# A change to a kernel

A Trainium2 kernel in raw Bass. Each change is traced through the code before it is run; then its result is given, and at the end why.

## The inputs

From the reference program:

~~~python
kernel_name = 'mk_seq_postln_d1_jaxref_r4_19c1e3'
~~~

The reference program's inputs, by name, type and shape:

~~~text
L0_attn_x: float32 [4, 1024, 512]
L0_attn_w_qkv: float32 [512, 6144]
L0_attn_w_o: float32 [2048, 512]
L0_ffn_router_w: float32 [32, 512]
L0_ffn_e_bias: float32 [32]
L0_ffn_W_gate: float32 [32, 512, 256]
L0_ffn_W_up: float32 [32, 512, 256]
L0_ffn_W_down: float32 [32, 256, 512]
L0_ffn_shared_gate: float32 [512, 512]
L0_ffn_shared_up: float32 [512, 512]
L0_ffn_shared_down: float32 [512, 512]
~~~

## The kernel

This version passes the check below. Parts that the changes do not touch are left out, as marked.

~~~python
from contextlib import ExitStack
import concourse.bass as bass
from concourse import mybir
F32 = mybir.dt.float32
F32R = mybir.dt.float32r
U32 = mybir.dt.uint32
BF16 = mybir.dt.bfloat16
ALU = mybir.AluOpType
ACT = mybir.ActivationFunctionType
AX_X = mybir.AxisListType.X
P = 128
NB = 512
HI, LO = 0, 1
# ... lines 14 to 17 left out
    def wait_ge(self, sem, value):
        if not (isinstance(value, int) and value <= 0):
            self.eng.wait_ge(sem, value)
class Chain:
    def __init__(self, eng, sem):
        self.eng, self.sem, self.n = eng, sem, 0
    def then(self, ins):
        ins.then_inc(self.sem, 1)
        self.n += 1
# ... lines 27 to 31 left out
    def step(self, ins):
        self.then(ins)
        self.settle()
RSQRT_SEED = 0x5F3759DF
NEWTON = 3
def ln_rsqrt(dve, link, eps, var, v, g, a, times=1.0):
# ... lines 38 to 41 left out
        link.step(dve.scalar_tensor_tensor(out=a, in0=g, scalar=-0.5, in1=g, op0=ALU.mult, op1=ALU.mult))
        link.step(dve.tensor_tensor(a, a, v, ALU.mult))
        link.step(dve.scalar_tensor_tensor(out=g, in0=a, scalar=1.5, in1=g, op0=ALU.add, op1=ALU.mult))
KEPT = []
class Norm1:
    def __init__(self, nc, ctx, D):
        self.stack = ExitStack()
        KEPT.append(self)
class Handover:
    def __init__(self, nc, ctx, E, D, I, C_SLOTS):
        self.c_slots = C_SLOTS
# ... lines 53 to 59 stand in the diff
    calls = KEPT.pop()
    with calls.stack as ctx:
# ... lines 62 to 68 stand in the diff
    H = w_o.shape[0] // DH
    M = B * H
    C = D // P
    T = S // P
    HALVES = S // NB
    PAIRS = M // 2
    PB = H // 2
    SCALE = float(DH) ** -0.5
    Q, K, V = range(3)
    G = 3 * HALVES
    assert T == 8 and HALVES == 2 and PB == T and C == 4
    N = B * S
    E = router_wT.shape[1]
    I = shared_w[0].shape[1]
    IE = weights[0].shape[2]
    KC, IC, EC = D // P, I // P, IE // P
    TT = NB // P
# ... lines 86 to 97 stand in the diff
    LATE = (1, 3, 5)
    PARTS_OF = {0: 0, 2: 1, 4: 0, 6: 1, 7: 0, 1: 0, 3: 1, 5: 0}
    ROWS_OF = {0: (2, 0), 1: (0, 0), 2: (1, 0), 3: (0, 1), 4: (2, 1), 5: (0, 2)}
    TURN_ORDER = tuple((c, False) for c in range(TURNS)) + tuple((c, True) for c in LATE)
# ... lines 102 to 105 left out
    def sb(name, shape, dt=F32, of=ctx):
        return of.enter_context(nc.sbuf_tensor(name, shape, dt))
    def sem(name):
        return ctx.enter_context(nc.semaphore(name))
    def rounded(tile):
        return tile.bitcast(F32)
    def as_rows(tile):
        return tile.rearrange("p (j d) -> p j d", j=TT)
    xt = sb("xt", [P, 2, 2, C, S], F32R)
# ... lines 115 to 121 stand in the diff
    before = sb("before", [P, P], BF16)
    every = sb("every", [P, P], BF16)
    iota_e = sb("iota_e", [P, E])
# ... lines 125 to 132 stand in the diff
    small = sb("small", [P, 3, TT])
# ... lines 134 to 144 stand in the diff
        cs = sb("cs", [P, 2, S], F32R, of=own_ctx)
        w_sb = sb("w_sb", [P, 2, 3, C, DH], F32R, of=own_ctx)
        wo_raw = sb("wo_raw", [P, 2, D], of=own_ctx)
        wo_sb = sb("wo_sb", [P, 2, 2, D], F32R, of=own_ctx)
        v_sb = sb("v_sb", [P, 2, S], of=own_ctx)
        val2 = sb("val2", [P, 2, 2, S], F32R, of=own_ctx)
        ones = sb("ones", [P, P], F32R, of=own_ctx)
# ... lines 152 to 161 left out
    parts = xt[:, 1].rearrange("p a c s -> p (a c s)").rearrange("p (q a k t) -> p q a k t", q=2, a=2, k=KC)
    wd_sb = parts[:, 1].rearrange("p a k t -> p (a k t)")\
        .rearrange("p (q a k d) -> p q a k d", q=2, a=2, k=EC)
    hb = qk[:, 0].rearrange("p r a s -> p (r a s)").rearrange("p (a k t) -> p a k t", a=2, k=IC)
    s_down = qk[:, 1].rearrange("p r a s -> p (r a s)").rearrange("p (a k i) -> p a k i", a=2, k=KC)
    sg = raws[:, 0:2 * NB].rearrange("p (f t) -> p f t", f=2)
# ... lines 168 to 179 stand in the diff
    o_shift = sb("o_shift", [P, TURNS, TT])
    o_mv = sb("o_mv", [P, TURNS, TT, 2])
# ... lines 182 to 192 stand in the diff
    pair_hi = sb("pair_hi", [P, TT * NG, 2])
    pair_lo = sb("pair_lo", [P, TT * NG, 2])
# ... lines 195 to 199 left out
    gi = sb("gi", [P, TT, 8], U32)
    g_hot = sb("g_hot", [P, TT, TKG, NG])
    g_mask = sb("g_mask", [P, TT, NG])
    masked = sb("masked", [P, TT, E])
# ... lines 204 to 219 stand in the diff
    p_o = psum[:, 6:8]
# ... lines 221 to 226 stand in the diff
    in_w = [sem(f"in_w{r}") for r in range(3)]
# ... lines 228 to 234 left out
    act_w, act_wo, act_x = sem("act_w"), sem("act_wo"), sem("act_x")
# ... lines 236 to 248 stand in the diff
    act_q, dve_st, act_ln = sem("act_q"), sem("dve_st"), sem("act_ln")
    pe_t, act_t, dve_t = sem("pe_t"), sem("act_t"), sem("dve_t")
    pe_r, dve_l, act_r = sem("pe_r"), sem("dve_l"), sem("act_r")
    dve_w, pe_c, dve_e = sem("dve_w"), sem("pe_c"), sem("dve_e")
# ... lines 253 to 256 left out
    in_ex = [[sem(f"in_ex{q}{h}") for h in range(2)] for q in range(2)]
    dve_who = sem("dve_who")
# ... lines 259 to 261 left out
    act_eh, dve_eh, pe_ey, act_ey = sem("act_eh"), sem("dve_eh"), sem("pe_ey"), sem("act_ey")
    in_late = [sem(f"in_late{q}") for q in range(2)]
    in_o = [sem(f"in_o{q}") for q in range(len(out_rows))]
    out_o = [sem(f"out_o{q}") for q in range(len(out_rows))]
    dve_o, act_o = sem("dve_o"), sem("act_o")
    def xt_part(par, part, c, at, size):
        whole = xt[:].rearrange("p a h c t -> p (a h c t)")
        return whole[:, bass.ds(par * (2 * C * S) + at + (part * C * S + c * S), size)]
    w_dram = w_qkv.rearrange("(c p) (r h f) -> p r h c f", p=P, r=3, f=DH)
    wo_dram = w_o.rearrange("(h p) d -> p h d", p=P)
# ... lines 272 to 277 stand in the diff
    def rows_of(dram, c):
        return dram.rearrange("(c j p) d -> c p j d", p=P, j=TT)[c]
# ... lines 280 to 283 left out
    def share(c):
# ... lines 285 to 292 stand in the diff
            [rows_c[:].rearrange("p j d -> p (j d)"), y_sb[:, 0:TT].rearrange("p j d -> p (j d)")][q - 2]
        return flat.rearrange("p (r k i) -> p r k i", r=2, k=KC)
    def down_of(e):
        q = e % RING
        flat = raw_own[:, q, GU:] if q < 2 else \
            [xT_flat[:, 0:EC * D], y_sb[:, TT:TT + EC].rearrange("p j d -> p (j d)")][q - 2]
# ... lines 299 to 327 left out
    def _(sp):
# ... lines 329 to 373 left out
        def load_rows(c):
            q, k = ROWS_OF[c]
            sp.dma_start(rows_buf[q], rows_of(x2, c)).then_inc(in_rows[q], 16)
        def store_x(c):
            on_sp.wait_ge(act_ln, TT * (c + 1))
            sp.dma_start(rows_of(x2, c), shared_rows(c)).then_inc(out_x[c - 6], 16)
        def store_a(c):
            on_sp.wait_ge(dve_a, TT * (share(c) + 1))
            sp.dma_start(rows_of(acc, c), shared_rows(c)).then_inc(out_a[c if c >= 6 else ROWS_OF[c][0]], 16)
# ... lines 383 to 392 left out
        def load_late(c):
# ... lines 394 to 401 left out
            sp.dma_start(x2_late[i % 2], rows_of(x2, c)).then_inc(in_late[i % 2], 16)
        def load_o(c):
            q = OUT_BUF[c]
            on_sp.wait_ge(out_o[q], 16 * OUT_USE[c])
            sp.dma_start(out_rows[q], rows_of(acc, c)).then_inc(in_o[q], 16)
        def store_o(c, tiles=range(TT)):
# ... lines 408 to 410 left out
            at = slice(tiles[0], tiles[-1] + 1)
            sp.dma_start(rows_of(out_v, c)[:, at], out_rows[q][:, at]).then_inc(out_o[q], 16)
# ... lines 413 to 416 left out
        load_w(1, 1)
# ... lines 418 to 425 stand in the diff
            with sp.Fori(2, PB - 1) as k:
# ... lines 427 to 439 left out
        sp.dma_start(r_raw[:], router_wT.rearrange("(k p) e -> p k e", p=P)).then_inc(in_r, 16)
        for h in range(2):
            two = slice(2 * h, 2 * h + 2)
            sp.dma_start(s_raw[:, two], shared_w[2].rearrange("(k p) i -> p k i", p=P)[:, two]).then_inc(in_d[h], 16)
# ... lines 444 to 458 left out
        sp.wait_ge(out_a[2], 32)
# ... lines 460 to 470 stand in the diff
        for e in range(RING - 1, E):
            load_expert(e)
        load_late(1)
        load_late(3)
# ... lines 475 to 480 stand in the diff
        load_late(5)
# ... lines 482 to 494 left out
    def _(pool):
        on_pool = Since(pool)
        def lo_w(m, r):
            on_pool.wait_ge(act_w, 3 * m + r + 1)
            pool.tensor_tensor(w_sb[:, LO, r], w_raw[:, r], rounded(w_sb[:, HI, r]), ALU.subtract)\
                .then_inc(pool_w, 1)
        def lo_wo(m, r):
            on_pool.wait_ge(act_wo, m + 1)
            pool.tensor_tensor(wo_sb[:, r, LO], wo_raw[:, r], rounded(wo_sb[:, r, HI]), ALU.subtract)\
                .then_inc(pool_wo, 1)
        def lo_x(k):
            on_pool.wait_ge(act_x, k + 1)
            par, at = x_piece(k)
            for c in range(C):
                ins = pool.tensor_tensor(xt_part(par, LO, c, at, P), x_raw[:, c],
                                         rounded(xt_part(par, HI, c, at, P)), ALU.subtract)
            ins.then_inc(pool_x, 1)
        def pair(i):
            for s in range(2):
# ... lines 514 to 524 left out
                if not is_last(i):
# ... lines 526 to 546 stand in the diff
                           pattern=[[-1, P]], channel_multiplier=1).then_inc(pool_c, 1)
        pool.affine_select(out=before[:], in_=every[:], compare_op=ALU.is_gt, fill=0.0, base=0,
                           pattern=[[1, P]], channel_multiplier=-1).then_inc(pool_c, 1)
# ... lines 550 to 557 stand in the diff
                lo_w(m, r)
# ... lines 559 to 561 left out
        for h in range(2):
            two = slice(2 * h, 2 * h + 2)
# ... lines 564 to 581 stand in the diff
        for q, times in ((1, 1), (2, 2), (6, 1), (7, 1)):
            pool.wait_ge(out_a[q], 16 * times)
        for e in range(E):
            if e + 4 < E:
                gather(e + 4)
            add(e)
    @block.scalar
    def _(act):
        on_act = Since(act)
# ... lines 591 to 602 left out
        def write_x(c, tiles=range(TT)):
            on_act.wait_ge(dve_st, c + 1)
            for j in tiles:
                at = (c % 2) * TT + j
                act.activation(y_sb[:, at], y_sb[:, at], ACT.Identity, bias=n_shift[:, c % 2, j:j + 1],
                               scale=n_scale[:, c % 2, j:j + 1]).then_inc(act_ln, 1)
        def hi_t(c, j, late=False):
            t = t_index(c, late)
            on_act.wait_ge(pe_t, TT * t + j + 1)
            if split(c, late):
# ... lines 613 to 617 left out
                elif j == 0:
                    on_act.wait_ge(pe_f, IC * {7: 3, 1: 5}.get(c, n - 1))
                to = parts[:, PARTS_OF[c], HI, :, cols(j)]
            else:
                if j == 0:
                    on_act.wait_ge(pe_o, T * PAIRS)
                    on_act.wait_ge(pe_r, c - 1)
# ... lines 625 to 631 stand in the diff
            else:
                on_act.wait_ge(pe_r, c + 1)
                act.activation(prob[:], p_r[:, :, 0], ACT.Sigmoid).then_inc(act_r, 1)
        def sigmoid(n, f):
            on_act.wait_ge(pe_f, IC * n + f + 1)
            if n == 0 and f == 0:
                on_act.wait_ge(pool_w, 3 * M)
            on_act.wait_ge(dve_f1, IC * n + f - 1)
            act.activation(sg[:, f % 2], p_f(f % 2, 0), ACT.Sigmoid).then_inc(act_f, 1)
        def hi_hidden(n, f):
            on_act.wait_ge(dve_f, IC * n + f + 1)
# ... lines 643 to 646 left out
            act.copy(hb[:, HI, f], hf[:, f % 2]).then_inc(act_h, 1)
# ... lines 648 to 650 left out
        def hi_down(e):
            on_act.wait_ge(in_ew[e % RING][2], 16 * (e // RING + 1))
            on_act.wait_ge(pe_ey, 2 * (e - 1))
            act.copy(wd_sb[:, e % 2, HI], down_of(e)).then_inc(act_wd, 1)
        def copy_x(e):
            for b in range(2):
                on_act.wait_ge(pe_et, 2 * e + b + 1)
# ... lines 658 to 663 stand in the diff
            act.activation(esg[:, e % 2], expert_hidden(e, 0), ACT.Sigmoid).then_inc(act_ef, 1)
        def hi_h(e):
            on_act.wait_ge(dve_ef, e + 1)
            on_act.wait_ge(pe_ey, 2 * (e - 1))
            act.copy(ehb[:, e % 2, HI], ehf[:, e % 2]).then_inc(act_eh, 1)
        def weigh_e(e, h):
# ... lines 670 to 676 stand in the diff
            on_act.wait_ge(dve_o, i + 1 + (c == 5 and tiles[0] == 2))
            for j in tiles:
                act.activation(out_rows[q][:, j], out_rows[q][:, j], ACT.Identity,
                               bias=o_shift[:, i, j:j + 1], scale=o_scale[:, i, j:j + 1]).then_inc(act_o, 1)
        def hi_w(m, r):
            on_act.wait_ge(in_w[r], 16 * (m + 1))
            on_act.wait_ge(pe_g, G * (m - 1) + 2 * r + 2)
            act.copy(w_sb[:, HI, r], w_raw[:, r]).then_inc(act_w, 1)
        def hi_wo(m, r, i):
            on_act.wait_ge(in_wo[r], 16 * i)
            on_act.wait_ge(pe_o, T * (i - 1))
            act.copy(wo_sb[:, r, HI], wo_raw[:, r]).then_inc(act_wo, 1)
        def hi_x(k, heads):
            on_act.wait_ge(in_x, 16 * (k - T + 1))
            on_act.wait_ge(pe_g, G * heads)
            par, at = x_piece(k)
            for c in range(C):
                ins = act.copy(xt_part(par, HI, c, at, P), x_raw[:, c])
            ins.then_inc(act_x, 1)
        def hi_g(m, par, g):
# ... lines 697 to 699 left out
            if r == V:
                if g == 4:
                    on_act.wait_ge(dve_v, 2 * (m - 1))
                act.copy(v_sb[:, par, at], p_g[:, g % 2]).then_inc(act_g, 1)
            else:
                if g == 0:
                    on_act.wait_ge(pe_s, T * (m - 1))
                act.activation(qk[:, par, r, HI, at], p_g[:, g % 2], ACT.Copy,
                               scale=SCALE if r == Q else 1.0).then_inc(act_g, 1)
        def hi_cs(m):
            on_act.wait_ge(dve_p, T * (m + 1))
            on_act.wait_ge(pe_cs, 2 * m)
            act.copy(cs[:, HI], colsum[:]).then_inc(act_cs, 1)
        def hi_val(m, r, i):
            on_act.wait_ge(dve_v, 2 * (m + 1))
            on_act.wait_ge(pe_o, T * (i - 1))
            act.copy(val2[:, r, HI], val[:, r]).then_inc(act_val, 1)
# ... lines 717 to 827 left out
        for f in range(IC):
            hidden(4, f)
        on_act.wait_ge(pe_f, IC * 4)
# ... lines 831 to 837 stand in the diff
        for e in range(E):
# ... lines 839 to 883 left out
    def _(dve):
        on_dve = Since(dve)
        tt, ts, stt = dve.tensor_tensor, dve.tensor_scalar, dve.scalar_tensor_tensor
        ro = Chain(dve, ro_c)
# ... lines 888 to 904 left out
        def scale_o(first, turns=1, tiles=range(TT)):
# ... lines 906 to 909 left out
            stt(out=o_shift[:, i, at], in0=o_mv[:, i, at, 0], scalar=-1.0, in1=o_scale[:, i, at],
                op0=ALU.mult, op1=ALU.mult).then_inc(dve_o, turns)
        def lo_t(c, j, late=False):
# ... lines 913 to 915 left out
            tt(two[:, LO], tile_t(t, j), rounded(two[:, HI]), ALU.subtract).then_inc(dve_t, 1)
        def add_logits(c):
            on_dve.wait_ge(pe_r, c + 1)
            on_dve.wait_ge(act_r, c)
            dve.tensor_reduce(logit[:], p_r.rearrange("p t a e -> p t e a"), AX_X, ALU.add).then_inc(dve_l, 1)
# ... lines 921 to 938 left out
        def choose_experts(c):
# ... lines 940 to 942 left out
            ro.then(tt(masked[:].rearrange("p t (g i) -> p (t g) i", i=GE),
                       sc[:].rearrange("p t (g i) -> p (t g) i", i=GE),
                       g_mask[:].rearrange("p t g -> p (t g)").unsqueeze(2).to_broadcast([P, TT * NG, GE]),
                       ALU.mult))
            ro.settle_idle(spare[:])
            for j in range(TT):
                ro.then(dve.max(e8[:, j], masked[:, j]))
            ro.settle_idle(spare[:])
            for j in range(TT):
# ... lines 952 to 988 stand in the diff
            if n == 0 and f == 0:
                on_dve.wait_ge(pool_x, T * (B + 1))
            tt(hf[:, f % 2], sg[:, f % 2], p_f(f % 2, 0), ALU.mult).then_inc(dve_f1, 1)
            on_dve.wait_ge(dve_f1, IC * n + f + 1)
            tt(hf[:, f % 2], hf[:, f % 2], p_f(f % 2, 1), ALU.mult).then_inc(dve_f, 1)
        def lo_hidden(n, f):
            on_dve.wait_ge(act_h, IC * n + f + 1)
            tt(hb[:, LO, f], hf[:, f % 2], rounded(hb[:, HI, f]), ALU.subtract).then_inc(dve_h, 1)
        def add_shared(u, j):
# ... lines 998 to 1002 left out
            else:
                rows = shared_rows(u)
                if u >= 6:
                    on_dve.wait_ge(out_x[u - 6], 16)
            tt(rows[:, j], rows[:, j], p_f(j // 2, j % 2), ALU.add).then_inc(dve_a, 1)
        def lo_down(e):
            on_dve.wait_ge(act_wd, e + 1)
            tt(wd_sb[:, e % 2, LO], down_of(e), rounded(wd_sb[:, e % 2, HI]), ALU.subtract).then_inc(dve_wd, 1)
        def times_e(e):
            on_dve.wait_ge(act_ef, e + 1)
            on_dve.wait_ge(act_eh, e - 1)
            tt(ehf[:, e % 2], esg[:, e % 2], expert_hidden(e, 0), ALU.mult).then_inc(dve_ef1, 1)
            on_dve.wait_ge(dve_ef1, e + 1)
            on_dve.wait_ge(pe_ef, 2 * (e + 1))
            tt(ehf[:, e % 2], ehf[:, e % 2], expert_hidden(e, 1), ALU.mult).then_inc(dve_ef, 1)
        def lo_h(e):
            on_dve.wait_ge(act_eh, e + 1)
            tt(ehb[:, e % 2, LO], ehf[:, e % 2], rounded(ehb[:, e % 2, HI]), ALU.subtract).then_inc(dve_eh, 1)
# ... lines 1021 to 1128 left out
        lo_hidden(0, 2)
        for j in range(6, 8):
            add_y(PAIRS, j)
        dve.wait_ge(act_s, 1)
# ... lines 1133 to 1139 stand in the diff
        lo_t(2, 1)
        choose_groups(0)
# ... lines 1142 to 1153 left out
        weigh(1)
        for n, u in enumerate(EARLY[1:3], 1):
# ... lines 1156 to 1161 stand in the diff
            times(n, 1)
# ... lines 1163 to 1168 stand in the diff
            lo_t(u + 2, 1)
            choose_groups(u + 1)
            times(n, 3)
            choose_experts(u + 1)
            lo_hidden(n, 3)
            lo_t(u + 2, 2)
            lo_t(u + 2, 3)
# ... lines 1176 to 1181 stand in the diff
        choose_groups(6)
        times(3, 0)
# ... lines 1184 to 1186 left out
        lo_hidden(3, 0)
        choose_experts(6)
        times(3, 1)
        lo_t(7, 2)
        lo_t(7, 3)
# ... lines 1192 to 1197 stand in the diff
        choose_groups(7)
        times(3, 3)
        choose_experts(7)
        lo_hidden(3, 3)
# ... lines 1202 to 1215 stand in the diff
            lo_down(e)
            times_e(e)
# ... lines 1218 to 1274 left out
    def _(pe):
        on_pe = Since(pe)
        def turn(c, j, late=False):
# ... lines 1278 to 1285 left out
            else:
                q, k = ROWS_OF[c]
# ... lines 1288 to 1294 stand in the diff
                on_pe.wait_ge(act_e, T * M)
            elif t == TURNS and j < 2:
# ... lines 1297 to 1303 left out
            for k in range(KC):
                ins = pe.transpose(tile_t(t, j)[:, k], rows[:, j, cols(k)], ident[:])
            ins.then_inc(pe_t, 1)
        def logits(c):
            if c == 0:
                on_pe.wait_ge(dve_y, T * PAIRS)
                on_pe.wait_ge(dve_s, 1)
            else:
                if split(c - 1, False):
                    on_pe.wait_ge(dve_l, share(c - 1) + 1)
                else:
                    on_pe.wait_ge(act_r, c)
            if split(c, False):
                on_pe.wait_ge(dve_t, TT * (share(c) + 1))
                x = parts[:, PARTS_OF[c]]
                for j in range(TT):
                    for k in range(KC):
                        pe.matmul(p_r[:, j], x[:, HI, k, cols(j)], r_sb[:, k], start=(k == 0), stop=False)
                        ins = pe.matmul(p_r[:, j, 0], x[:, LO, k, cols(j)], r_sb[:, k, HI], start=False,
                                        stop=(k == KC - 1))
            else:
                on_pe.wait_ge(act_t, TT * (c + 1))
                for j in range(TT):
                    for k in range(KC):
                        ins = pe.matmul(p_r[:, j, 0], xT_plain[:, k, cols(j)], r_raw[:, k],
# ... lines 1329 to 1336 stand in the diff
                if j < TT:
                    terms += [(before, j, k) for k in range(TOPK)]
# ... lines 1339 to 1344 stand in the diff
                on_pe.wait_ge(dve_t, TT * (n + 1))
                if n == 0 and f == 0:
                    on_pe.wait_ge(pool_x, T * (B + 1))
                elif n == 0 and f == 1:
                    on_pe.wait_ge(act_e, T * M - 1)
                elif f >= 2:
                    on_pe.wait_ge(dve_f, IC * n + f - 1)
                elif n == len(EARLY):
                    on_pe.wait_ge(dve_ef, E - 1 + f)
                else:
                    on_pe.wait_ge(dve_a, TT * (n - 1) + 2 * f + 2)
            for i in of:
                r, k, (a, b) = i // (KC * len(PASSES)), i // len(PASSES) % KC, PASSES[i % len(PASSES)]
                at = slice(r * I + f * P, r * I + f * P + P)
                ins = pe.matmul(p_f(f % 2, r), s_gu[:, a, k, at], parts[:, PARTS_OF[u], b, k],
                                start=(k == 0 and (a, b) == PASSES[0]),
                                stop=(k == KC - 1 and (a, b) == PASSES[-1]))
            if of[-1] == 2 * KC * len(PASSES) - 1:
                ins.then_inc(pe_f, 1)
        def down_part(j, chunks):
            for k in chunks:
                for a, b in PASSES:
                    ins = pe.matmul(p_f(j // 2, j % 2), hb[:, a, k, cols(j)], s_down[:, b, k],
                                    start=(k == 0 and (a, b) == PASSES[0]),
                                    stop=(k == IC - 1 and (a, b) == PASSES[-1]))
            if k == IC - 1:
                ins.then_inc(pe_d, 1)
        def down(n):
            if n == 0:
                on_pe.wait_ge(pool_s, 2)
            on_pe.wait_ge(dve_h, IC * (n + 1) - 1)
            for j in range(TT):
                if j == 2:
                    on_pe.wait_ge(dve_f, IC * (n + 1))
                down_part(j, range(IC - 1))
            on_pe.wait_ge(dve_h, IC * (n + 1))
            for j in range(TT):
                down_part(j, [IC - 1])
        def transposes(e):
            for h in range(2):
                on_pe.wait_ge(in_ex[e % 2][h], 16 * (e // 2 + 1))
            for b in range(2):
                on_pe.wait_ge(act_et, 2 * (e - 1) + b + 1)
                for k in range(2 * b, 2 * b + 2):
                    for h in range(2):
                        at = (k % 2) * C_SLOTS + h * HALF
                        ins = pe.transpose(p_t[:, b, at:at + HALF], xg[:, e % 2, h, k * P:k * P + P],
                                           ident[0:HALF, 0:HALF])
                ins.then_inc(pe_et, 1)
        def expert_gate_up(e):
# ... lines 1395 to 1398 left out
            for r in range(2):
                on_pe.wait_ge(in_ew[e % RING][r], 16 * (e // RING + 1))
                for ic in range(EC):
                    for k in range(KC):
                        ins = pe.matmul(expert_hidden(e, r)[:, ic * C_SLOTS:(ic + 1) * C_SLOTS],
# ... lines 1404 to 1406 left out
        def expert_down(e):
            on_pe.wait_ge(dve_wd, e + 1)
            on_pe.wait_ge(dve_eh, e + 1)
            for h in range(2):
                on_pe.wait_ge(act_ey, 2 * (e - 1) + h + 1)
                for ic in range(EC):
                    at = ic * C_SLOTS + h * HALF
                    for a, b in PASSES:
                        ins = pe.matmul(psum[0:HALF, 6 + h], ehb[:, e % 2, a, at:at + HALF], wd_sb[:, e % 2, b, ic],
# ... lines 1416 to 1418 left out
        def project(m, par, g, batch_par):
# ... lines 1420 to 1424 left out
            for c in range(C):
                for a, b in PASSES:
                    ins = pe.matmul(p_g[:, g % 2], w_sb[:, a, r, c],
# ... lines 1428 to 1431 left out
        def scores(n, par, t):
# ... lines 1433 to 1436 left out
            for a, b in PASSES:
                for half in range(HALVES):
                    keys = slice(half * NB, half * NB + NB)
                    ins = pe.matmul(p_s[:, t % 2, keys], qk[:, par, Q, a, at], qk[:, par, K, b, keys],
                                    start=((a, b) == PASSES[0]), stop=((a, b) == PASSES[-1]))
            ins.then_inc(pe_s, 1)
        def spread(m):
            on_pe.wait_ge(dve_cs, m + 1)
            for half in range(HALVES):
                at = slice(half * NB, half * NB + NB)
                for part in (HI, LO):
                    ins = pe.matmul(p_o[:, half], ones[:], cs[:, part, at],
                                    start=(part == HI), stop=(part == LO))
                ins.then_inc(pe_cs, 1)
        def out_tile(i, j):
# ... lines 1452 to 1456 left out
            for r in range(2):
                for a, b in PASSES:
                    ins = pe.matmul(p_o[:, j % 2], val2[:, r, a, at], wo_sb[:, r, b],
# ... lines 1460 to 1514 left out
        logits(1)
# ... lines 1516 to 1518 left out
        count(0)
# ... lines 1520 to 1532 stand in the diff
            turn(u + 2, 1)
            gate_up(n, 3)
# ... lines 1535 to 1540 stand in the diff
        turn(7, 0)
        turn(7, 1)
        gate_up(3, 1)
# ... lines 1544 to 1559 stand in the diff
        for e in range(E):
# ... lines 1561 to 1593 left out
def build(nc, x, xT, w_qkv, w_o, router_wT, e_bias, w_gate, w_up, w_down, gate_T, up_T, down_T, out):
    B, S, D = x.shape
    N, E = B * S, w_gate.shape[0]
    a, b = N_EXPERTS_FACTOR
    c_slots = -(-a * N // (b * E))
    def scratch(name, shape):
        return nc.dram_tensor(name, shape, F32, kind="Internal").ap()
    y, x2, acc = (scratch(n, (N, D)) for n in ("y_rows", "x2_rows", "acc_rows"))
    table = scratch("slot_table", (E * c_slots, 2))
    weights = (w_gate, w_up, w_down)
    with ExitStack() as ctx:
        norm1 = Norm1(nc, ctx, x.shape[2])
# ... lines 1606 to 1637 left out
    args.append(nc.dram_tensor("out_rows", x.shape, F32, kind="ExternalOutput").ap())
# ... lines 1639 to 1641 left out
~~~

## The check

Each version is built for the chip and then run in the instruction-level simulator with its race detector on. The run must end, and the outputs must be finite and agree with the reference within bounds. A version can fail by a data race, a semaphore race, a deadlock, NaN or inf, wrong values, a read of memory that it has not written, or a refusal by the build. The simulator fills memory that was never written with NaN and refuses most reads of bytes that still belong to an earlier tile.

## Change 1, to the kernel above

~~~diff
--- before.py
+++ after.py
@@ -53,7 +53,7 @@
 def attention(nc, norm1, x, xT, w_qkv, w_o, y):
     norm1.attention = (x, xT, w_qkv, w_o)
 def route_and_share(nc, norm1, ready, y, router_wT, e_bias, gate_T, up_T, down_T, weights, x2, acc, table, C_SLOTS):
-    norm1.routing = (router_wT, e_bias, (gate_T, up_T, down_T), x2, table)
+    norm1.routing = (router_wT, e_bias, (gate_T, up_T, down_T))
 def experts(nc, ready, weights, x2, acc, C_SLOTS):
     KEPT[-1].experts = (weights, C_SLOTS)
 def last_norm(nc, acc, out):
@@ -62,7 +62,7 @@
         layer(nc, ctx, calls, acc, out)
 def layer(nc, ctx, calls, acc, out):
     x, xT, w_qkv, w_o = calls.attention
-    router_wT, e_bias, shared_w, x2, table = calls.routing
+    router_wT, e_bias, shared_w = calls.routing
     weights, C_SLOTS = calls.experts
     B, S, D = x.shape
     DH = 128
@@ -86,12 +86,10 @@
     TURNS = N // NB
     TOPK, NG, TKG, GE, ROUTED = 4, 8, 3, E // 8, 2.5
     HALF = C_SLOTS // 2
-    COLS = 2 * E
-    NOBODY = 2.0 * N
+    NOBODY = 2 * N
     RING = 4
     GU = 2 * KC * IE
     WORDS = GU + EC * D
-    UNDER_WAY = 2
     EPS = 1e-5
     assert KC == 4 and IC == 4 and EC == 2 and GE == 4 and TURNS == 8 and 2 * I == S
     EARLY = (0, 2, 4, 6, 7)
@@ -115,7 +113,7 @@
     qk = sb("qk", [P, 2, 2, 2, S], F32R)
     raws = sb("raws", [P, 4 * NB])
     y_sb = sb("y_sb", [P, T, D])
-    rows_a = sb("rows_a", [P, TT, D])
+    rows_a_own = sb("rows_a", [P, TT * D + 4 * E])
     rows_b = sb("rows_b", [P, TT, D])
     rows_c = sb("rows_c", [P, TT, D])
     ident = sb("ident", [P, P])
@@ -125,8 +123,6 @@
     iota_g = sb("iota_g", [P, NG])
     bias = sb("bias", [P, E])
     taken = sb("taken", [P, E])
-    token = sb("token", [P, TT, TOPK])
-    empty = sb("empty", [P, COLS * HALF // P, 2])
     bn = sb("bn", [P, TT, 6])
     n_mean = sb("n_mean", [P, 2, TT])
     n_square = sb("n_square", [P, 2, TT])
@@ -134,11 +130,12 @@
     spare = sb("spare", [P, 1])
     n_scale = sb("n_scale", [P, 2, TT])
     n_shift = sb("n_shift", [P, 2, TT])
-    aligned = sb("aligned", [P, 104])
+    aligned = sb("aligned", [P, 72])
+    rows_a = as_rows(rows_a_own[:, 0:TT * D])
     by_two = lambda tile: tile.rearrange("p j d -> p (j d)").rearrange("p (a s) -> p a s", a=2)
     w_raw = raws[:, 0:3 * C * DH].rearrange("p (r c f) -> p r c f", r=3, c=C)
     x_raw = raws[:, 3 * C * DH:4 * C * DH].rearrange("p (c t) -> p c t", c=C)
-    ex = by_two(rows_a[:])
+    ex = by_two(rows_a)
     val = by_two(rows_b[:])
     with ExitStack() as own_ctx:
         colsum = sb("colsum", [P, S], of=own_ctx)
@@ -168,12 +165,21 @@
     hf = raws[:, 2 * NB:4 * NB].rearrange("p (f t) -> p f t", f=2)
     raw_own = sb("raw_own", [P, 2, WORDS])
     xT_flat = sb("xT_flat", [P, TT * D])
+    exT = sb("exT", [P, 2, KC, C_SLOTS])
+    with ExitStack() as table_ctx:
+        place_hot = sb("place_hot", [P, TT * TOPK, C_SLOTS], BF16, of=table_ctx)
+        named_hot = sb("named_hot", [P, TT * TOPK, 2, E], BF16, of=table_ctx)
+        dense = sb("dense", [P, 2, TT, E], of=table_ctx)
+        tmp = sb("tmp", [P, TT, TOPK, E], of=table_ctx)
     ehb = sb("ehb", [P, 2, 2, EC * C_SLOTS], F32R)
-    exT = sb("exT", [P, 2, KC, C_SLOTS])
     esg = sb("esg", [P, 2, EC * C_SLOTS])
     ehf = sb("ehf", [P, 2, EC * C_SLOTS])
-    slots = sb("slots", [HALF, 2 * E, 2])
-    who = sb("who", [HALF, 2 * E], U32)
+    found = sb("found", [HALF, 2, 2, E])
+    named = sb("named", [HALF, 2, 2, E])
+    who = sb("who", [HALF, 2, E], U32)
+    slot_w = sb("slot_w", [HALF, E, 2])
+    iota_s = sb("iota_s", [P, C_SLOTS])
+    names = sb("names", [P, TURNS * TT * TOPK, 2])
     r_raw = sb("r_raw", [P, KC, E])
     r_sb = sb("r_sb", [P, KC, 2, E], F32R)
     o_scale = sb("o_scale", [P, TURNS, TT])
@@ -182,11 +188,11 @@
     o_small = sb("o_small", [P, 2, TURNS, TT])
     s_raw = raw_own[:, 0, 0:KC * I].rearrange("p (k i) -> p k i", k=KC)
     xT_plain = xT_flat[:].rearrange("p (k t) -> p k t", k=KC)
-    rows_buf = [rows_a[:], rows_b[:], rows_c[:]]
-    xg = rows_a[0:HALF].rearrange("p (q h) d -> p q h d", q=2)
+    rows_buf = [rows_a, rows_b[:], rows_c[:]]
+    xg = rows_a_own[0:HALF].rearrange("p (q h d) -> p q h d", q=2, h=2)
     yo = rows_b[0:HALF].rearrange("p (q h) d -> p q h d", q=2)
     x2_late = [as_rows(raw_own[:, q, 0:TT * D]) for q in range(2)]
-    out_rows = [rows_c[:], y_sb[:, 0:TT], as_rows(xT_flat[:]), rows_a[:], rows_b[:], y_sb[:, TT:2 * TT]]
+    out_rows = [rows_c[:], y_sb[:, 0:TT], as_rows(xT_flat[:]), rows_a, rows_b[:], y_sb[:, TT:2 * TT]]
     logit = sb("logit", [P, TT, E])
     prob = sb("prob", [P, TT, E])
     sc = sb("sc", [P, TT, E])
@@ -204,16 +210,11 @@
     e8 = sb("e8", [P, TT, 8])
     ei = sb("ei", [P, TT, 8], U32)
     hot = sb("hot", [P, TT, TOPK, E], BF16)
-    tmp = sb("tmp", [P, TT, TOPK, E])
-    wk = sb("wk", [P, TT, TOPK])
+    mask = sb("mask", [P, TT, E])
     wsum = sb("wsum", [P, TT])
     winv = sb("winv", [P, TT])
     pos = sb("pos", [P, TT, E])
     pos_k = sb("pos_k", [P, TT, TOPK])
-    second = sb("second", [P, TT, TOPK])
-    column = sb("column", [P, TT, TOPK])
-    slot = sb("slot", [P, 2, TT, TOPK], U32)
-    entry = sb("entry", [P, 2, TT, TOPK, 2])
     psum = ctx.enter_context(nc.psum_tensor("banks", [P, 8, NB], F32))
     p_s = psum[:, 0:4].rearrange("p (a h) t -> p a (h t)", a=2)
     p_g = psum[:, 4:6]
@@ -221,6 +222,7 @@
     p_t = psum[:, 2:4]
     p_r = psum[:, 6, 0:TT * 2 * E].rearrange("p (t a e) -> p t a e", t=TT, a=2)
     p_c = psum[:, 7]
+    p_k = psum[0:HALF, 7, (TT + 1) * E:(TT + 1) * E + 4 * E].rearrange("p (h v e) -> p h v e", h=2, v=2)
     p_y = psum[:, 6:8]
     def p_f(b, r):
         return psum[:, (4, 0)[b] + r]
@@ -236,13 +238,12 @@
     dve_m, dve_r, dve_p, dve_g = sem("dve_m"), sem("dve_r"), sem("dve_p"), sem("dve_g")
     dve_cs, dve_v, dve_val, dve_y, dve_1 = sem("dve_cs"), sem("dve_v"), sem("dve_val"), sem("dve_y"), sem("dve_1")
     pool_w, pool_wo, pool_x = sem("pool_w"), sem("pool_wo"), sem("pool_x")
-    in_r, in_b, out_e = sem("in_r"), sem("in_b"), sem("out_e")
+    in_r, in_b, out_w = sem("in_r"), sem("in_b"), [sem(f"out_w{q}") for q in range(2)]
     in_d = [sem(f"in_d{h}") for h in range(2)]
     in_rows = [sem(f"in_rows{q}") for q in range(3)]
     out_x = [sem(f"out_x{q}") for q in range(2)]
     out_a = {q: sem(f"out_a{q}") for q in (1, 2, 6, 7)}
-    out_t = [sem(f"out_t{q}") for q in range(UNDER_WAY)]
-    in_t = sem("in_t")
+    pool_k, pe_k, dve_k, act_wt = sem("pool_k"), sem("pe_k"), sem("dve_k"), sem("act_wt")
     act_s, dve_s, pool_s = sem("act_s"), sem("dve_s"), sem("pool_s")
     pool_i, pool_c = sem("pool_i"), sem("pool_c")
     ro_c, ln_c = sem("ro_c"), sem("ln_c")
@@ -272,6 +273,8 @@
     xT_dram = xT.rearrange("(c p) (n t) -> p n c t", p=P, t=P)
     gu_dram = [shared_w[r].rearrange("(c p) (n t) -> p n c t", p=P, t=P) for r in range(2)]
     x_rows = x.rearrange("b (j p) d -> p b j d", p=P)
+    x2_wide = nc.dram_tensor("x2_wide", (N, D + E), F32, kind="Internal").ap()
+    x2, weights_of = x2_wide[:, 0:D], x2_wide[:, D:D + E]
     x2_rows = x2.rearrange("(b j p) d -> p b j d", p=P, j=T)
     acc_rows = acc.rearrange("(b j p) d -> p b j d", p=P, j=T)
     out_v = out.rearrange("b s d -> (b s) d")
@@ -285,8 +288,6 @@
         return SHARE_ORDER.index(c)
     def shared_rows(c):
         return y_sb[:, (c - 6) * TT:(c - 5) * TT] if c >= 6 else rows_buf[ROWS_OF[c][0]]
-    def scattered(q, n):
-        return (n - q + UNDER_WAY - 1) // UNDER_WAY
     def gate_up_of(e):
         q = e % RING
         flat = raw_own[:, q, 0:GU] if q < 2 else \
@@ -418,8 +419,6 @@
         for j in range(T):
             load_y(0, j)
         sp.dma_start(bias[:], e_bias.partition_broadcast(P)).then_inc(in_b, 16)
-        sp.wait_ge(pool_c, 2)
-        sp.dma_start(table.rearrange("(p n) w -> p n w", p=P), empty[:]).then_inc(out_e, 16)
         for b in range(B - 1):
             pair(b, 0)
             pair(b, 1)
@@ -460,11 +459,6 @@
         sp.wait_ge(pe_r, 6)
         load_expert(2)
         store_a(6)
-        for q in range(2):
-            sp.wait_ge(out_x[q], 16)
-        for q in range(UNDER_WAY):
-            sp.wait_ge(out_t[q], 16 * scattered(q, TURNS * TT * TOPK))
-        sp.dma_start(slots[:], table.rearrange("(p n) w -> p n w", p=HALF)).then_inc(in_t, 16)
         store_a(7)
         for q in (6, 7):
             sp.wait_ge(out_a[q], 16)
@@ -475,6 +469,7 @@
         for h in range(2):
             sp.wait_ge(out_ey[h], 16 * E)
         sp.wait_ge(pe_ef, 2 * E)
+        sp.wait_ge(act_wt, E)
         sp.wait_ge(act_wd, E)
         sp.wait_ge(dve_wd, E)
         load_o(0)
@@ -526,21 +521,21 @@
                     lo_w(n + 2, V)
         def gather(e):
             on_pool.wait_ge(pe_et, 2 * (e - 1))
+            on_pool.wait_ge(act_wt, e - 1)
             for h in range(2):
-                pool.indirect_dma_start(xg[:, e % 2, h], None, x2,
-                                        bass.IndirectOffsetOnAxis(who[:, 2 * e + h:2 * e + h + 1], 0),
+                pool.indirect_dma_start(xg[:, e % 2, h], None, x2_wide,
+                                        bass.IndirectOffsetOnAxis(who[:, h, e:e + 1], 0),
                                         bounds_check=N - 1, oob_is_err=False).then_inc(in_ex[e % 2][h], 16)
         def add(e):
             for h in range(2):
                 on_pool.wait_ge(act_ey, 2 * e + h + 1)
                 for g in range(2):
                     on_pool.wait_ge(out_ey[g], 16 * e)
-                pool.indirect_dma_start(acc, bass.IndirectOffsetOnAxis(who[:, 2 * e + h:2 * e + h + 1], 0),
+                pool.indirect_dma_start(acc, bass.IndirectOffsetOnAxis(who[:, h, e:e + 1], 0),
                                         yo[:, e % 2, h], None, bounds_check=N - 1, oob_is_err=False,
                                         compute_op=ALU.add).then_inc(out_ey[h], 16)
         pool.memset(ident[:], 0.0).then_inc(pool_i, 1)
         pool.memset(every[:], 1.0).then_inc(pool_i, 1)
-        pool.memset(empty[:], NOBODY).then_inc(pool_c, 1)
         pool.memset(taken[:], 0.0).then_inc(pool_c, 1)
         pool.wait_ge(pool_i, 2)
         pool.affine_select(out=ident[:], in_=ident[:], compare_op=ALU.not_equal, fill=1.0, base=0,
@@ -550,8 +545,6 @@
         pool.iota(iota_e[:], [[1, E]], base=0, channel_multiplier=0,
                   allow_small_or_imprecise_dtypes=True).then_inc(pool_c, 1)
         pool.iota(iota_g[:], [[1, NG]], base=0, channel_multiplier=0,
-                  allow_small_or_imprecise_dtypes=True).then_inc(pool_c, 1)
-        pool.iota(token[:], [[P, TT], [0, TOPK]], base=-NB, channel_multiplier=1,
                   allow_small_or_imprecise_dtypes=True).then_inc(pool_c, 1)
         for m in range(2):
             for r in range(3):
@@ -564,18 +557,20 @@
             pool.wait_ge(act_s, 2 + h)
             pool.tensor_tensor(s_down[:, LO, two], s_raw[:, two], rounded(s_down[:, HI, two]),
                                ALU.subtract).then_inc(pool_s, 1)
-        pool.wait_ge(out_e, 16)
+        pool.iota(iota_s[:], [[1, C_SLOTS]], base=0, channel_multiplier=0,
+                  allow_small_or_imprecise_dtypes=True).then_inc(pool_k, 1)
+        pool.iota(names[:, :, 0], [[0, TURNS * TT * TOPK]], base=1, channel_multiplier=1,
+                  allow_small_or_imprecise_dtypes=True).then_inc(pool_k, 1)
+        pool.iota(names[:, :, 1].rearrange("p (t k) -> p t k", k=TOPK), [[1, TURNS * TT], [0, TOPK]], base=0,
+                  channel_multiplier=0, allow_small_or_imprecise_dtypes=True).then_inc(pool_k, 1)
         for c in range(TURNS):
-            on_pool.wait_ge(dve_e, c + 1)
-            for j in range(TT):
-                for k in range(TOPK):
-                    i = (c * TT + j) * TOPK + k
-                    on_pool.wait_ge(out_t[i % UNDER_WAY], 16 * (i // UNDER_WAY))
-                    pool.indirect_dma_start(
-                        table, bass.IndirectOffsetOnAxis(slot[:, c % 2, j, k:k + 1], 0),
-                        entry[:, c % 2, j, k], None,
-                        bounds_check=C_SLOTS * E - 1, oob_is_err=False).then_inc(out_t[i % UNDER_WAY], 16)
+            on_pool.wait_ge(dve_w, 2 * c + 2)
+            pool.dma_start(rows_of(weights_of, c), dense[:, c % 2]).then_inc(out_w[c % 2], 16)
         pool.wait_ge(pe_t, TT * 6)
+        for q in range(2):
+            pool.wait_ge(out_x[q], 16)
+        for q in range(2):
+            pool.wait_ge(out_w[q], 16 * TURNS // 2)
         pool.wait_ge(dve_who, 1)
         for e in range(4):
             gather(e)
@@ -625,7 +620,7 @@
                 to = xT_plain[:, :, cols(j)]
             act.copy(to, tile_t(t, j)).then_inc(act_t, 1)
         def sigmoid_r(c):
-            on_act.wait_ge(dve_w, c)
+            on_act.wait_ge(dve_w, 2 * c)
             if split(c, False):
                 on_act.wait_ge(dve_l, share(c) + 1)
                 act.activation(prob[:], logit[:], ACT.Sigmoid).then_inc(act_r, 1)
@@ -658,6 +653,9 @@
                 if b == 0:
                     on_act.wait_ge(pe_ef, 2 * (e - 1))
                 act.copy(exT[:, e % 2, 2 * b:2 * b + 2], transposed(b)).then_inc(act_et, 1)
+            for h in range(2):
+                on_act.wait_ge(in_ex[e % 2][h], 16 * (e // 2 + 1))
+            act.copy(slot_w[:, e], xg[:, e % 2, :, D + e]).then_inc(act_wt, 1)
         def sigmoid_e(e):
             on_act.wait_ge(pe_ef, 2 * e + 1)
             on_act.wait_ge(dve_ef1, e - 1)
@@ -670,7 +668,7 @@
             on_act.wait_ge(pe_ey, 2 * e + h + 1)
             on_act.wait_ge(out_ey[h], 16 * (e - 1))
             act.activation(yo[:, e % 2, h], p_y[0:HALF, h], ACT.Copy,
-                           scale=slots[:, 2 * e + h, 1:2]).then_inc(act_ey, 1)
+                           scale=slot_w[:, e, h:h + 1]).then_inc(act_ey, 1)
         def write_o(c, tiles=range(TT)):
             q = OUT_BUF[c]
             i = OUT_ORDER.index(c)
@@ -831,7 +829,6 @@
         hi_down(0)
         copy_x(0)
         copy_x(1)
-        on_act.wait_ge(in_t, 16)
         on_act.wait_ge(out_a[1], 16)
         sigmoid_e(0)
         hi_h(0)
@@ -952,37 +949,48 @@
                 ro.then(dve.max_index(ei[:, j], e8[:, j], masked[:, j]))
             ro.settle()
         def weigh(c):
-            par = c % 2
             on_dve.wait_ge(pe_c, c)
-            for q in range(UNDER_WAY):
-                on_dve.wait_ge(out_t[q], 16 * scattered(q, TT * TOPK * max(c - 1, 0)))
+            on_dve.wait_ge(out_w[c % 2], 16 * (c // 2))
             ro.step(tt(hot[:], ei[:, :, 0:TOPK].unsqueeze(3).to_broadcast([P, TT, TOPK, E]),
                        iota_e[:].unsqueeze(1).unsqueeze(1).to_broadcast([P, TT, TOPK, E]), ALU.is_equal))
-            ro.step(tt(tmp[:], hot[:], prob[:].unsqueeze(2).to_broadcast([P, TT, TOPK, E]), ALU.mult))
-            ro.step(dve.tensor_reduce(wk[:], tmp[:], AX_X, ALU.add))
             dve.nop().then_inc(dve_w, 1)
-            ro.step(dve.tensor_reduce(wsum[:], wk[:], AX_X, ALU.add))
+            ro.step(dve.tensor_reduce(mask[:], hot[:].rearrange("p t k e -> p t e k"), AX_X, ALU.max))
+            ro.step(tt(mask[:], mask[:], prob[:], ALU.mult))
+            ro.step(dve.tensor_reduce(wsum[:], mask[:], AX_X, ALU.add))
             ro.step(ts(winv[:], wsum[:], 1e-20, None, ALU.add))
             ro.step(dve.reciprocal(wsum[:], winv[:]))
-            ro.step(tt(wk[:], wk[:], wsum[:].unsqueeze(2).to_broadcast([P, TT, TOPK]), ALU.mult))
-            ro.then(ts(entry[:, par, :, :, 1], wk[:], ROUTED, None, ALU.mult))
-            ro.step(ts(token[:], token[:], float(NB), None, ALU.add))
-            ro.then(dve.tensor_copy(entry[:, par, :, :, 0], token[:]))
+            stt(out=dense[:, c % 2], in0=mask[:], scalar=ROUTED, in1=wsum[:].unsqueeze(2).to_broadcast([P, TT, E]),
+                op0=ALU.mult, op1=ALU.mult).then_inc(dve_w, 1)
         def place(c):
-            par = c % 2
+            i = slice(c * TT * TOPK, (c + 1) * TT * TOPK)
             counts = p_c[:, 0:(TT + 1) * E].rearrange("p (t e) -> p t e", e=E)
+            on_dve.wait_ge(pe_k, c)
+            on_dve.wait_ge(pool_k, 3)
+            tt(named_hot[:], hot[:].rearrange("p t k e -> p (t k) e").unsqueeze(2)
+               .to_broadcast([P, TT * TOPK, 2, E]),
+               names[:, i].unsqueeze(3).to_broadcast([P, TT * TOPK, 2, E]), ALU.mult).then_inc(dve_e, 1)
             on_dve.wait_ge(pe_c, c + 1)
             ro.step(tt(pos[:], counts[:, 0:TT], taken[:].unsqueeze(1).to_broadcast([P, TT, E]), ALU.add))
             ro.then(tt(taken[:], taken[:], counts[:, TT], ALU.add))
             ro.step(tt(tmp[:], hot[:], pos[:].unsqueeze(2).to_broadcast([P, TT, TOPK, E]), ALU.mult))
             ro.step(dve.tensor_reduce(pos_k[:], tmp[:], AX_X, ALU.add))
-            ro.then(ts(second[:], pos_k[:], float(HALF), None, ALU.is_ge))
-            ro.step(ts(column[:], ei[:, :, 0:TOPK], 2.0, None, ALU.mult))
-            ro.step(stt(out=column[:], in0=second[:], scalar=float(1 - HALF * COLS), in1=column[:],
+            tt(place_hot[:], pos_k[:].rearrange("p t k -> p (t k)").unsqueeze(2)
+               .to_broadcast([P, TT * TOPK, C_SLOTS]),
+               iota_s[:].unsqueeze(1).to_broadcast([P, TT * TOPK, C_SLOTS]), ALU.is_equal).then_inc(dve_e, 1)
+        def collect(c):
+            on_dve.wait_ge(pe_k, c + 1)
+            if c == 0:
+                dve.tensor_copy(found[:], p_k).then_inc(dve_k, 1)
+            else:
+                on_dve.wait_ge(dve_k, c)
+                tt(found[:], found[:], p_k, ALU.add).then_inc(dve_k, 1)
+        def name():
+            on_dve.wait_ge(dve_k, TURNS)
+            ro.then(stt(out=named[:, :, 0], in0=found[:, :, 1], scalar=float(P), in1=found[:, :, 0],
                         op0=ALU.mult, op1=ALU.add))
-            ro.step(stt(out=slot[:, par], in0=pos_k[:], scalar=float(COLS), in1=column[:],
-                        op0=ALU.mult, op1=ALU.add))
-            dve.nop().then_inc(dve_e, 1)
+            ro.step(ts(named[:, :, 1], found[:, :, 0], 0.0, float(NOBODY + 1), ALU.is_equal, ALU.mult))
+            stt(out=who[:], in0=named[:, :, 0], scalar=-1.0, in1=named[:, :, 1], op0=ALU.add, op1=ALU.add)\
+                .then_inc(dve_who, 1)
         def times(n, f):
             on_dve.wait_ge(act_f, IC * n + f + 1)
             on_dve.wait_ge(act_h, IC * n + f - 1)
@@ -1133,7 +1141,7 @@
         tt(r_sb[:, :, LO], r_raw[:], rounded(r_sb[:, :, HI]), ALU.subtract).then_inc(dve_s, 1)
         times(0, 3)
         lo_hidden(0, 3)
-        dve.wait_ge(pool_c, 7)
+        dve.wait_ge(pool_c, 5)
         dve.wait_ge(in_b, 16)
         add_logits(0)
         lo_t(2, 0)
@@ -1156,6 +1164,8 @@
             add_logits(u)
             choose_groups(u)
             times(n, 0)
+            if u == 2:
+                collect(0)
             place(u - 1)
             lo_hidden(n, 0)
             choose_experts(u)
@@ -1163,6 +1173,7 @@
             weigh(u)
             lo_hidden(n, 1)
             times(n, 2)
+            collect(u - 1)
             lo_hidden(n, 2)
             place(u)
             lo_t(u + 2, 0)
@@ -1176,6 +1187,7 @@
             weigh(u + 1)
             for j in range(TT):
                 add_shared(u, j)
+            collect(u)
             if u == 2:
                 scale_x(7)
         add_logits(6)
@@ -1192,6 +1204,7 @@
         weigh(6)
         lo_hidden(3, 1)
         times(3, 2)
+        collect(5)
         place(6)
         lo_hidden(3, 2)
         add_logits(7)
@@ -1202,14 +1215,18 @@
         weigh(7)
         for j in range(TT):
             add_shared(6, j)
+        collect(6)
         times(4, 0)
         place(7)
         lo_hidden(4, 0)
-        for f in range(1, IC):
-            times(4, f)
-            lo_hidden(4, f)
-        dve.wait_ge(in_t, 16)
-        dve.tensor_copy(who[:], slots[:, :, 0]).then_inc(dve_who, 1)
+        times(4, 1)
+        lo_hidden(4, 1)
+        times(4, 2)
+        collect(7)
+        name()
+        lo_hidden(4, 2)
+        times(4, 3)
+        lo_hidden(4, 3)
         for j in range(TT):
             add_shared(7, j)
         for e in range(E):
@@ -1288,7 +1305,7 @@
                 on_pe.wait_ge(in_rows[q], 16 * (k + 1))
                 rows = rows_buf[q]
             if t == 0 and j < 2:
-                on_pe.wait_ge(pool_c, 7)
+                on_pe.wait_ge(pool_c, 5)
                 on_pe.wait_ge(act_g, G * M)
                 on_pe.wait_ge(dve_g, 4 * M)
             elif t == 1 and j < 2:
@@ -1329,8 +1346,9 @@
                                         start=(k == 0), stop=(k == KC - 1))
             ins.then_inc(pe_r, 1)
         def count(c):
-            on_pe.wait_ge(dve_w, c + 1)
-            on_pe.wait_ge(dve_e, c)
+            on_pe.wait_ge(dve_w, 2 * c + 1)
+            on_pe.wait_ge(dve_e, 2 * c)
+            on_pe.wait_ge(dve_k, c)
             for j in range(TT + 1):
                 to = p_c[:, j * E:j * E + E]
                 terms = [(every, i, k) for i in range(min(j, TT)) for k in range(TOPK)]
@@ -1339,6 +1357,15 @@
                 for n, (mask, i, k) in enumerate(terms):
                     ins = pe.matmul(to, mask[:], hot[:, i, k], start=(n == 0), stop=(n == len(terms) - 1))
             ins.then_inc(pe_c, 1)
+        def fill(c):
+            on_pe.wait_ge(dve_e, 2 * c + 2)
+            on_pe.wait_ge(dve_k, c)
+            for h in range(2):
+                for i in range(TT * TOPK):
+                    ins = pe.matmul(p_k[:, h].rearrange("p v e -> p (v e)"), place_hot[:, i, h * HALF:(h + 1) * HALF],
+                                    named_hot[:, i].rearrange("p v e -> p (v e)"),
+                                    start=(i == 0), stop=(i == TT * TOPK - 1))
+            ins.then_inc(pe_k, 1)
         def gate_up(n, f, of=range(2 * KC * len(PASSES))):
             u = SHARE_ORDER[n]
             if of[0] == 0:
@@ -1520,13 +1547,16 @@
         logits(2)
         for n, u in enumerate(EARLY[1:3], 1):
             gate_up(n, 0)
-            count(u - 1)
+            if u == 2:
+                fill(0)
             turn(u + 1, 0)
             turn(u + 1, 1)
+            count(u - 1)
             gate_up(n, 1)
             turn(u + 1, 2)
             turn(u + 1, 3)
             gate_up(n, 2)
+            fill(u - 1)
             logits(u + 1)
             count(u)
             turn(u + 2, 0)
@@ -1535,6 +1565,7 @@
             turn(u + 2, 2)
             turn(u + 2, 3)
             down(n)
+            fill(u)
             logits(u + 2)
         gate_up(3, 0)
         count(5)
@@ -1544,16 +1575,19 @@
         turn(7, 2)
         turn(7, 3)
         gate_up(3, 2)
+        fill(5)
+        logits(7)
         count(6)
-        logits(7)
         gate_up(3, 3)
         down(3)
+        fill(6)
         gate_up(4, 0)
         count(7)
-        for f in range(1, IC):
-            gate_up(4, f)
+        gate_up(4, 1)
+        gate_up(4, 2)
+        fill(7)
+        gate_up(4, 3)
         down(4)
-        on_pe.wait_ge(dve_e, TURNS)
         transposes(0)
         transposes(1)
         expert_gate_up(0)
~~~

### Trace

1. Hunks in order.
- `norm1.routing` drops `x2` and `table`; `layer` unpacks three names.
- `COLS` and `UNDER_WAY` go; `NOBODY` becomes an integer.
- `rows_a` becomes a view of `rows_a_own [P, TT*D+4*E]`; `token` and `empty` go; `aligned` shrinks to 72.
- `exT` moves up; `place_hot`, `named_hot`, `dense`, `tmp` live in `table_ctx`, closed before `ehb`, `esg`, `ehf`.
- New `found`, `named`, `who [HALF,2,E]`, `slot_w`, `iota_s`, `names`, `mask`; `slots`, `wk`, `slot`, `entry` and others go.
- `xg` rows widen to D+E; `p_k` sits in bank 7 beside `p_c`.
- Semaphores `out_w`, `pool_k`, `pe_k`, `dve_k`, `act_wt` come; `out_e`, `out_t`, `in_t` go.
- DRAM `x2_wide` holds rows and dense weights.
- SP loses the table store and load. Pool gets three iotas, weight stores and wide gathers.
- ACT copies weights into `slot_w`. DVE gets new `weigh`, `place`, `collect`, `name`. PE gets `fill` and a new order.

2. Constants. E=32, N=4096, TT=4, D=512. The prefix before `own_ctx` changes by +128 words (rows_a), -16 (token), -32 (aligned) and -HALF (empty: 64·HALF/128·2), which is zero for HALF=80. This suggests C_SLOTS=160, a value the printed code allows but does not itself state.

3. Is `table_ctx` aliasing safe? With C_SLOTS=160, `place_hot` 5120, `named_hot` 2048, `dense` 1024 and `tmp` 2048 make 10240 bytes; `ehb` 5120, `esg` 2560 and `ehf` 2560 make 10240. The first write to the later tiles is `sigmoid_e(0)`, after `pe_ef` 1. That needs `transposes(0)`, hence `gather(0)`, which follows `pool.wait_ge(out_w[q], 16 * TURNS // 2)`: all reads of `dense` are over. PE has passed `fill(7)`, and DVE finished `tmp` before it. Ordered.

4. Early writes over attention's tiles. `iota_s` and `names` begin after 24576+8192+5120+10240+1536 = 49664 bytes of the reused region, where the printed attention tiles put `val2` (45056 to 61440). Could Pool write while `out_tile` still reads? Pool's iotas follow `act_s` 3, which rests on `in_d`; SP issues those loads after `r_raw`. The old `r_raw` sat at 48896, in the same half of `val2`, so whatever SP wait protected it also precedes the `s_raw` loads. The wait itself is left out. `weigh(0)` follows `logits(0)`, which waits `dve_y, T * PAIRS`.

5. `pool_c`: `taken`, `ident`, `before`, `iota_e`, `iota_g` make 5, matching both `wait_ge(pool_c, 5)`.

6. Bank 7: can PE write while DVE reads? `p_c` covers columns 0 to 159, `p_k` 160 to 287. `count(c)` waits `dve_e` 2c and `dve_k` c, so `place(c-1)` and `collect(c-1)` are done. `fill(c)` waits `dve_e` 2c+2, so `place(c)` has read the counts. `collect(c)` waits `pe_k` c+1, and the next writer `count(c+1)` waits `dve_k` c+1. Do starts destroy partial sums? The Trainium skill's PSUM page says a first matmul clears bits, not data, over the whole bank; every group here ends before the next begins, so stored results survive. Later, `expert_down` writes bank 7 only after `dve_eh`, issued after `collect(7)`.

7. PE against DVE order. PE: count(0), fill(0), count(1), fill(1), count(2), fill(2), and so on to count(7), fill(7). First trip: `gate_up(1,0)`, fill(0) needs `place(0)`; DVE does `times(1,0)`, `collect(0)`, `place(1)`; count(1) needs `dve_w` 3, `dve_e` 2, `dve_k` 1, all earlier on DVE. The interposed `turn(3,0..1)` have waits partly left out. Middle, u=4: count(4) needs `dve_k` 4 from `collect(3)` after `times(2,2)`; fill(3) precedes it. Tail: `logits(7)` needs `lo_t(7,3)`, issued before `place(6)`; count(6) needs `collect(5)`, which precedes `place(6)`. fill(7) follows `gate_up(4,2)`, matching `times(4,2)`, `collect(7)`. No cycle among printed waits. `place(0)` itself and the ACT order lie in omitted lines.

8. `weigh`: `hot` is overwritten after `pe_c` c; its readers on DVE, the `named_hot` product among them, are earlier and covered by the `ro` waits that follow them. `dense[:, c%2]` waits `out_w[c%2]` 16·(c//2): c=2 needs 16, c=7 needs 48. This also stops two stores sharing a semaphore in flight. `dve_w` gains two per turn: sigmoid at 2c, count at 2c+1, Pool at 2c+2 agree. The value prob·2.5/sum equals the old `entry[:, par, :, :, 1]`.

9. Names. Partition+1 is at most 128 and tile index at most 31, exact in BF16. `place_hot` selects a slot, `named_hot` the expert, so the matmul sum gives one name per slot. Positions of 160 or above match no `iota_s` entry and drop, as the old bounds check did. A slot with `found` zero gives 0-1+8193 = 8192, out of bounds. A tile row gives 128·t+p. Operands have at most three free dimensions, and `collect` has one PSUM input.

10. Gather. `out_x` for rows 6 and 7 is waited directly; rows 0 to 5 rest on `pe_t, TT * 6`, whose turns consumed loaded rows. Overwriting `xg[e%2]` waits `pe_et` 2(e-1) and `act_wt` e-1. `load_o` into `rows_a` follows `act_wt, E`. The removed SP `out_x` wait: `add_shared(6/7)` waits it before `store_a`, and SP waits `out_a` before going on.

11. `slot_w`: ACT writes it in `copy_x(e)` and reads it as a scale in `weigh_e`. Same-engine order alone is not enough, but `weigh_e` waits `pe_ey`, which needs `dve_eh`, which needs `act_eh` from `hi_h(e)`, later on the FIFO ACT queue. The Trainium skill's PSUM page calls that queue strict FIFO.

12. Never-written bytes. `xg[:, 1, 1]` covers words 1632 to 2175 of `rows_a_own`; words 2048 to 2175 have no writer before `gather(1)`. If expert 1 had an empty slot in its second half, its skipped row would feed unwritten bytes to the transposes and to `slot_w`. The mean load is 4096·4/32 = 512 against 160 slots, so slots should be full; the drawn bias is not printed. After one full gather the bytes stay written. The `xg[:, 0]` rows lie within `rows_a`, written earlier.

13. Weighing. No printed line yields a certain fault; the residual risks are step 12 on a starved expert 1 and the hidden orders of steps 4 and 7. The riskiest new access is the wide gather of `x2_wide`, closed by the Pool waits on `out_x`, `out_w` and `dve_who`. The forecast is that the version should pass.

Verdict before the run: it passes the check (chance of passing: 75 in 100).

### Result

The version produced NaN or inf.

~~~text
NonfiniteError: banks has 7680 nan elements, 18.75%
~~~

## Trying a fix

Step 12 found it. The message's 7680 of 40960 elements fit `transposed(1)`: words 2048 to 2143 of `xg[:, 1, 1]` make 96 partitions, times 80 columns, out of 128·2·160. The wider tail needs a first write, ordered before any gather, covering the weight words too.

~~~diff
--- before.py
+++ after.py
@@ -537,6 +537,7 @@
         pool.memset(ident[:], 0.0).then_inc(pool_i, 1)
         pool.memset(every[:], 1.0).then_inc(pool_i, 1)
+        pool.memset(rows_a_own[:, TT * D:], 0.0).then_inc(pool_i, 1)
         pool.memset(taken[:], 0.0).then_inc(pool_c, 1)
-        pool.wait_ge(pool_i, 2)
+        pool.wait_ge(pool_i, 3)
         pool.affine_select(out=ident[:], in_=ident[:], compare_op=ALU.not_equal, fill=1.0, base=0,
                            pattern=[[-1, P]], channel_multiplier=1).then_inc(pool_c, 1)
~~~

The memset writes words 2048 to 2175 before Pool passes `pool_i` 3, so every later gather is ordered after it and skipped rows keep finite bytes. Nothing printed uses those words earlier. No space is added and `pool_c` stays at 5. An unseen wait on `pool_i` is unlikely. What remains is a fault behind the NaN, in the expert phase: the order on `slot_w` or the stale rows, which are finite and whose adds are dropped. Chance of passing: 85 in 100.

The patched version passed the check.

The pass confirms that a finite first write to the tail of `rows_a_own` removes the NaN. It does not show which instruction reported it, or whether one slot or all 80 were empty; the patched version was not run on a chip. The patch cures the fault and keeps the whole change. It gives up only a little freedom: Pool's setup after `pool.wait_ge(pool_i, 3)` now also waits for the memset.

## Why change 1 failed

The rule is the check's: unwritten memory is NaN, and a gather with `oob_is_err=False` writes nothing for a skipped row. Before the change, `xg` was four rows of D words inside `rows_a`, which earlier row loads had written, so a skipped row still held finite data.

On a chip the words hold leftovers. Whether a NaN pattern there would reach other slots depends on how the transpose treats it, which was not run.

The trace in hindsight. Step 12 stood on the fault and let it go. It placed the unwritten words correctly, then argued that "The mean load is 4096·4/32 = 512 against 160 slots, so slots should be full". A mean bounds no single expert: routing by scores plus `bias` can starve one. The printed code provides for empty slots, with `float(NOBODY + 1)` where `found` equals zero, so the first odd gather could not be assumed to write every row.

Its remark that "After one full gather the bytes stay written" pins expert 1: had that expert filled the second half, no later odd expert could meet unwritten words. Step 13 then ranked this as residual and named the wide gather as the riskiest access, closed by waits. Those waits order the gather but say nothing about skipped rows.

To carry over. When a buffer read after a gather with `oob_is_err=False` is widened, check that every new byte that is read has an earlier writer that does not depend on the gather, or that the gather is certain to write it. An average load does not show that a particular expert's slots are full.
